# A change to a kernel

A Trainium2 kernel in raw Bass. Each change is traced through the code before it is run; then its result is given, and at the end why.

## The reference

~~~python
import numpy as np
import jax
import jax.numpy as jnp
def _softmax(x, axis=-1):
    return jax.nn.softmax(x, axis=axis)
def _gelu(x):
    return jax.nn.gelu(x, approximate=True)
def _silu(x):
    return jax.nn.silu(x)
def _sigmoid(x):
    return jax.nn.sigmoid(x)
def _layernorm(x, axis=-1, eps=1e-05):
    m = jnp.mean(x, axis=axis, keepdims=True)
    v = jnp.var(x, axis=axis, keepdims=True)
    return (x - m) / jnp.sqrt(v + eps)
def _scatter_add(tgt, idx, src, axis=0):
    return tgt.at[idx].add(src)
def _segment_sum(src, seg, n):
    return jax.ops.segment_sum(src, seg, n)
kernel_name = 'mk_xattn_ffn_d1_seqx_r4_2a9f97'
def setup_inputs(seed: int=0):
    np.random.seed(seed)
    _w = jnp.asarray
    def _rec_inputs():
        import jax
        import jax.numpy as jnp
        _rk = jax.random.key(seed)
        x = 0.5 + 0.2887 * jax.random.normal(jax.random.fold_in(_rk, 1), (4, 512, 512), jnp.float32)
        _lenS = 512 - jax.random.randint(jax.random.fold_in(_rk, 7), (4,), 0, max(1, 512 // 4) + 1, jnp.int32)
        _lenS2 = 512 - jax.random.randint(jax.random.fold_in(_rk, 8), (4,), 0, max(1, 512 // 4) + 1, jnp.int32)
        _ctx_512P = jax.random.normal(jax.random.fold_in(_rk, 11), (4, 16, 128), jnp.float32)
        _ctx_512c = jax.random.dirichlet(jax.random.fold_in(_rk, 511), 0.3 * jnp.ones((16,), jnp.float32), (4, 512))
        _ctx_512t = jnp.einsum('bsk,bkd->bsd', _ctx_512c, _ctx_512P)
        _ctx_512t = _ctx_512t * jax.lax.rsqrt(jnp.mean(jnp.square(_ctx_512t)) + 1e-12) * 0.953939
        ctx_512 = -0.000392918 + 0.999932 * (_ctx_512t + 0.3 * jax.random.normal(jax.random.fold_in(_rk, 611), (4, 512, 128), jnp.float32))
        return (x, ctx_512)
    x, ctx_512 = _rec_inputs()
    def _L0_xattn_setup():
        import jax, jax.numpy as jnp
        import numpy as np
        B, N, D = (16, 512, 128)
        H = 4
        TOP_K_RATIO = 0.3
        key = jax.random.key(seed)
        k1, k2, k3, k4 = jax.random.split(key, 4)
        h = jax.random.normal(k1, (B, N, D), dtype=jnp.float32)
        adj_raw = jax.random.uniform(k2, (B, N, N), dtype=jnp.float32)
        lim = 1.0 / np.sqrt(D)
        Wq = jax.random.uniform(k3, (D, D), minval=-lim, maxval=lim, dtype=jnp.float32)
        Wk = jax.random.uniform(k4, (D, D), minval=-lim, maxval=lim, dtype=jnp.float32)
        gamma_raw = jnp.float32(-0.85)
        return {'h': h, 'adj_raw': adj_raw, 'Wq': Wq, 'Wk': Wk, 'gamma_raw': gamma_raw}
    _L0_xattn_all = _L0_xattn_setup()
    _L0_xattn_in = {k: v for k, v in _L0_xattn_all.items() if k in ('Wq', 'Wk', 'gamma_raw')}
    del _L0_xattn_all
    def _L0_ffn_setup():
        import jax, jax.numpy as jnp
        import numpy as np
        B, S, H, I, E, TOP_K, NS = (2, 512, 512, 352, 8, 2, 2)
        SI = I * NS
        INIT = 0.02
        key = jax.random.key(seed)
        ks = jax.random.split(key, 9)
        f32 = jnp.float32
        return {'hidden_states': jax.random.normal(ks[0], (B, S, H), f32), 'router_w': jax.random.normal(ks[1], (E, H), f32) * INIT, 'gate_w': jax.random.normal(ks[2], (E, H, I), f32) * INIT, 'up_w': jax.random.normal(ks[3], (E, H, I), f32) * INIT, 'down_w': jax.random.normal(ks[4], (E, I, H), f32) * INIT, 's_gate_w': jax.random.normal(ks[5], (H, SI), f32) * INIT, 's_gate_b': jnp.zeros((SI,), f32), 's_up_w': jax.random.normal(ks[6], (H, SI), f32) * INIT, 's_up_b': jnp.zeros((SI,), f32), 's_down_w': jax.random.normal(ks[7], (SI, H), f32) * INIT, 's_down_b': jnp.zeros((H,), f32)}
    _L0_ffn_all = _L0_ffn_setup()
    _L0_ffn_in = {k: v for k, v in _L0_ffn_all.items() if k in ('router_w', 'gate_w', 'up_w', 'down_w', 's_gate_w', 's_gate_b', 's_up_w', 's_up_b', 's_down_w', 's_down_b')}
    del _L0_ffn_all
    return {'x': x, 'ctx_512': ctx_512, 'L0_xattn_Wq': _L0_xattn_in['Wq'], 'L0_xattn_Wk': _L0_xattn_in['Wk'], 'L0_xattn_gamma_raw': _L0_xattn_in['gamma_raw'], 'L0_ffn_router_w': _L0_ffn_in['router_w'], 'L0_ffn_gate_w': _L0_ffn_in['gate_w'], 'L0_ffn_up_w': _L0_ffn_in['up_w'], 'L0_ffn_down_w': _L0_ffn_in['down_w'], 'L0_ffn_s_gate_w': _L0_ffn_in['s_gate_w'], 'L0_ffn_s_gate_b': _L0_ffn_in['s_gate_b'], 'L0_ffn_s_up_w': _L0_ffn_in['s_up_w'], 'L0_ffn_s_up_b': _L0_ffn_in['s_up_b'], 'L0_ffn_s_down_w': _L0_ffn_in['s_down_w'], 'L0_ffn_s_down_b': _L0_ffn_in['s_down_b']}
def reference(x, ctx_512, L0_xattn_Wq, L0_xattn_Wk, L0_xattn_gamma_raw, L0_ffn_router_w, L0_ffn_gate_w, L0_ffn_up_w, L0_ffn_down_w, L0_ffn_s_gate_w, L0_ffn_s_gate_b, L0_ffn_s_up_w, L0_ffn_s_up_b, L0_ffn_s_down_w, L0_ffn_s_down_b):
    import jax
    import jax.numpy as jnp
    def _L0_xattn_ref(h, adj_raw, Wq, Wk, gamma_raw):
        import jax, jax.numpy as jnp
        import numpy as np
        B, N, D = (16, 512, 128)
        H = 4
        TOP_K_RATIO = 0.3
        b, n, dm = h.shape
        d = dm // H
        Q = (h @ Wq.T).reshape(b, n, H, d).transpose(0, 2, 1, 3)
        K = (h @ Wk.T).reshape(b, n, H, d).transpose(0, 2, 1, 3)
        sim = jnp.einsum('bhnd,bhmd->bnm', Q, K) / (jnp.sqrt(jnp.float32(d)) * H)
        k = max(1, int(n * TOP_K_RATIO))
        topk_vals = jax.lax.top_k(sim, k)[0]
        threshold = topk_vals[:, :, -1:]
        sparse_mask = (sim >= threshold).astype(sim.dtype)
        A_learned = jax.nn.sigmoid(sim) * sparse_mask
        A_learned = (A_learned + jnp.swapaxes(A_learned, -1, -2)) * 0.5
        gamma = jax.nn.sigmoid(gamma_raw)
        return (1.0 - gamma) * adj_raw + gamma * A_learned
    def _L0_ffn_ref(hidden_states, router_w, gate_w, up_w, down_w, s_gate_w, s_gate_b, s_up_w, s_up_b, s_down_w, s_down_b):
        import jax, jax.numpy as jnp
        import numpy as np
        B, S, H, I, E, TOP_K, NS = (2, 512, 512, 352, 8, 2, 2)
        SI = I * NS
        INIT = 0.02
        b, s, h = hidden_states.shape
        x = hidden_states.reshape(-1, h)
        T = x.shape[0]
        num_experts = router_w.shape[0]
        logits = x @ router_w.T
        probs = jax.nn.softmax(logits.astype(jnp.float32), axis=-1)
        topk_w, topk_idx = jax.lax.top_k(probs, TOP_K)
        topk_w = topk_w / jnp.sum(topk_w, axis=-1, keepdims=True)
        combine = jnp.zeros((T, num_experts), probs.dtype)
        combine = combine.at[jnp.arange(T)[:, None], topk_idx].add(topk_w)
        def expert_step(acc, ws):
            gw, uw, dw, ce = ws
            out = jax.nn.silu(x @ gw) * (x @ uw) @ dw
            return (acc + ce[:, None].astype(out.dtype) * out, None)
        moe_out, _ = jax.lax.scan(expert_step, jnp.zeros_like(x), (gate_w, up_w, down_w, combine.T))
        shared = jax.nn.silu(x @ s_gate_w + s_gate_b) * (x @ s_up_w + s_up_b) @ s_down_w + s_down_b
        return (moe_out + shared).reshape(b, s, h)
    x = x + _L0_xattn_ref(ctx_512, _layernorm(x, axis=-1), L0_xattn_Wq, L0_xattn_Wk, L0_xattn_gamma_raw)
    x = x + _L0_ffn_ref(_layernorm(x, axis=-1), L0_ffn_router_w, L0_ffn_gate_w, L0_ffn_up_w, L0_ffn_down_w, L0_ffn_s_gate_w, L0_ffn_s_gate_b, L0_ffn_s_up_w, L0_ffn_s_up_b, L0_ffn_s_down_w, L0_ffn_s_down_b)
    return x
_drawn_inputs = setup_inputs
def setup_inputs(seed=0):
    import zlib
    import numpy as np
    out = dict(_drawn_inputs(seed))
    spreads = {'L0_ffn_s_gate_b': (0.0, 0.681),
     'L0_ffn_s_up_b': (0.0, 0.681),
     'L0_ffn_s_down_b': (0.0, 0.1)}
    factors = {}
    for name, (base, spread) in spreads.items():
        noise = np.random.default_rng([zlib.crc32(name.encode()), seed]).standard_normal(out[name].shape)
        drawn = base * np.exp(spread * noise) if base else spread * noise
        out[name] = jnp.asarray(drawn.astype(out[name].dtype))
    for name, factor in factors.items():
        out[name] = (out[name] * factor).astype(out[name].dtype)
    return out
~~~

## The kernel

This version passes the check below. Parts that the changes do not touch are left out, as marked.

~~~python
from contextlib import ExitStack
import concourse.bass as bass
from concourse import mybir
F32 = mybir.dt.float32
F16 = mybir.dt.float16
I32 = mybir.dt.int32
U32 = mybir.dt.uint32
ALU = mybir.AluOpType
ACT = mybir.ActivationFunctionType
AX = mybir.AxisListType
P = 128
NB, S, D = 4, 512, 512
TB = S // P
NT = NB * TB
T = NB * S
C = 128
KD = D // P
E, TOPK = 8, 2
I = 352
SI = 704
# ... lines 21 to 29 left out
XS, WS, HS = 16.0, 64.0, 4.0
XW = XS * WS
HW = HS * WS
# ... lines 33 to 35 left out
SH_TAIL = SI - 5 * P
SH_ZERO = [0, 0, 0, 0, 0, P - SH_TAIL]
DC, SC = len(DOWN_ROWS), len(SH_ROWS)
GU = 2 * I
GU_HI, GU_LO = 0, KD * GU
DN_HI, DN_LO = 2 * KD * GU, 2 * KD * GU + DC * D
EW = DN_LO + DC * D
# ... lines 43 to 45 left out
BLOCKS = T * TOPK // P + E - 1
SURE = 33
HEAD_BLOCKS = 21
GROUP = 8
TABLE_AT = {3: (0, 8), 4: (8, 16), 5: (16, 2 * NT)}
PLACES = 4
# ... lines 52 to 57 stand in the diff
        g, u = 2 * c * SI, (2 * c + 1) * SI
        units.append(([("s_gate", None, c * P, 0, SI)], SG_HI + g, SG_LO + g, SI, 0))
        units.append(([("s_up", None, c * P, 5 * P, SH_TAIL), ("s_up", None, c * P, 0, 5 * P)], SG_HI + u, SG_LO + u, SI, 0))
    for q in range(SC):
        units.append(([("s_down", None, SH_ROWS[q], 0, D)], SD_HI + q * D, SD_LO + q * D, D, SH_ZERO[q]))
# ... lines 63 to 72 left out
PER_EXPERT = KD + DC
RANKED = EARLY + SC
# ... lines 75 to 81 stand in the diff
assert sum(SECOND_AT) + BLOCK_UNITS * HEAD_BLOCKS == len(UNITS) - SECOND
assert all(sum(SECOND_AT) + BLOCK_UNITS * min(4 * r - 1, HEAD_BLOCKS) >= PER_EXPERT * r for r in range(1, E))
def place_of(n):
    return (n - RANKED) % PLACES
def stage_counts():
    at, out = [0] * PLACES, []
# ... lines 88 to 95 left out
def build(nc, x, ctx_in, wq, wk, gamma, router, gate, up, down, s_gate, s_gate_b, s_up, s_up_b, s_down, s_down_b,
          out, xn_dram):
    es = ExitStack()
    def sb(name, shape, dt=F32):
        return es.enter_context(nc.sbuf_tensor(name, shape, dt))
    def sem(name):
        return es.enter_context(nc.semaphore(name))
    def staged(n):
        cols = UNITS[n][3]
        if n < RANKED:
            at = 3 * EW + 2 * SI * n
            return W[:, at:at + 2 * cols].bitcast(F32), d_early[n]
# ... lines 108 to 110 left out
        return simf[:, (place - 2) * SI:(place - 2) * SI + cols], d_stage[place]
    dram = {"gate": gate, "up": up, "down": down, "s_gate": s_gate, "s_up": s_up, "s_down": s_down}
# ... lines 113 to 120 stand in the diff
    xT = sb("xT", [P, 2, KD, S], F16)
    hS = sb("hS", [P, 2, SC, S], F16)
    sgt = sb("sgt", [P, 2, S])
    stage = sb("stage", [P, 2, SI])
    below = sb("below", [P, S])
    sdb = sb("sdb", [1, 2, D], F16)
# ... lines 127 to 143 left out
    over = sb("over", [P, TB])
# ... lines 145 to 153 left out
    spare = sb("spare", [P, 1])
    lg = sb("lg", [P, NT, E])
# ... lines 156 to 166 stand in the diff
    ys = W[:, 2 * EW:2 * EW + TB * 2 * D].bitcast(F32).rearrange("p (t d) -> p t d", t=TB)
    sigB = W[:, 2 * EW + TB * 2 * D:2 * EW + TB * 2 * D + 4 * S].bitcast(F32).rearrange("p (t s) -> p t s", t=2)
    sigs = [sigA[:, 0, :], sigA[:, 1, :], sigB[:, 0, :], sigB[:, 1, :]]
    ylasts = [ylast[:, 0, :], ylast[:, 1, :], xb[:, 0, :], xb[:, 1, :]]
# ... lines 171 to 176 left out
    def rv(at, n):
        return rt[:, at:at + n]
    iota = rv(0, P)
    io8 = rv(128, 8)
    tokn = rv(892, 2 * NT)
    ef = rv(152, 2 * NT).rearrange("p (k g) -> p k g", k=2)
    wtn = rv(184, 2 * NT)
    wt = wtn.rearrange("p (g k) -> p k g", k=2)
    sel = rv(216, 2 * NT * E).rearrange("p (k g e) -> p k g e", k=2, g=NT)
    slotr = rv(472, NT * E).rearrange("p (g e) -> p g e", g=NT)
    prod = below[:, 0:2 * NT * E].rearrange("p (k g e) -> p k g e", k=2, g=NT)
    posn = rv(600, 2 * NT)
    pos = posn.rearrange("p (g k) -> p k g", k=2)
# ... lines 190 to 197 stand in the diff
    first = rv(816, E)
    k128 = rv(832, 16)
    dumf = rv(848, 1)
    base_f = rv(849, BLOCKS)
    used_f = rv(849 + BLOCKS, 1)
    key = rv(924, E)
    sorted_key = rv(932, E)
    above_ = rv(940, E * E).rearrange("p (e f) -> p e f", e=E)
    order = rv(1004, E)
    selsum = ysh[:, 0, 0:64].bitcast(F16)
    upper = ysh[:, 0, 64:128].bitcast(F16)
# ... lines 209 to 216 stand in the diff
    used_i = sb("used_i", [P, 1], I32)
    used = used_i[0:1, :]
    gidx = sb("gidx", [P, 2], I32)
    sidx = sb("sidx", [P, 2], I32)
    above = below[:, :].bitcast(mybir.dt.uint8).rearrange("p (t s) -> p t s", t=TB)
    signs = sb("signs", [P, ACT_TILES, S // 2], mybir.dt.uint16)[:, :, :].rearrange("p a s -> p (a s)").bitcast(mybir.dt.int8).rearrange("p (a s) -> p a s", a=ACT_TILES)
    bank = [es.enter_context(nc.psum_tensor(f"bank{i}", [P, 512], F32)) for i in range(8)]
    d_w = sem("d_w")
    d_in = sem("d_in")
    d_early = [sem(f"d_early{i}") for i in range(RANKED)]
    d_ctx = sem("d_ctx")
# ... lines 228 to 233 stand in the diff
    d_xg = [sem(f"d_xg{i}") for i in range(2)]
    d_sc = [sem(f"d_sc{i}") for i in range(2)]
    s_const = sem("s_const")
    s_zero = sem("s_zero")
# ... lines 238 to 249 left out
    s_A = sem("s_A")
# ... lines 251 to 257 left out
    s_badr = sem("s_badr")
# ... lines 259 to 282 left out
    s_wt = sem("s_wt")
    s_sel = sem("s_sel")
    s_rank = sem("s_rank")
    s_oneh = sem("s_oneh")
    s_tabp = sem("s_tabp")
    s_route = sem("s_route")
    s_x2ps = sem("s_x2ps")
    s_x2 = sem("s_x2")
# ... lines 291 to 294 left out
    s_h2hi = sem("s_h2hi")
    s_h2lo = sem("s_h2lo")
# ... lines 297 to 306 stand in the diff
        sp.dma_start(below[:, C:2 * C], wk).then_inc(d_w, 16)
        sp.dma_start(kT[:, :].rearrange("p (t c) -> p t c", t=TB), ctx_in[0].rearrange("(t p) c -> p t c", p=P)).then_inc(d_ctx, 16)
        def load(n):
            place, loaded = staged(n)
            at = 0
            for name, _, row, col, cols in UNITS[n][0]:
                sp.dma_start(place[:, at:at + cols], dram[name][row:row + P, col:col + cols]).then_inc(loaded, 16)
                at += cols
        def load_x(b):
            if b > 1:
                sp.wait_ge(s_nlo, TB * (b - 1))
            sp.dma_start(xs[b % 2][:, :, :], x[b].rearrange("(t p) d -> p t d", p=P)).then_inc(d_x[b % 2], 16)
# ... lines 319 to 321 left out
        sp.dma_start(gam[:, 0:1], gamma.to_broadcast([P, 1])).then_inc(d_in, 16)
        sp.dma_start(ysh[0:E, 0, :], router).then_inc(d_in, 16)
        sp.dma_start(ysh[0:1, 1, :], s_down_b).then_inc(d_in, 16)
        for n, v in enumerate((s_gate_b, s_up_b)):
            for q in range(SC):
                if n == 0 and q == SC - 1:
                    sp.dma_start(bias[0:SH_TAIL, n, q:q + 1], v[5 * P:SI, :]).then_inc(d_in, 16)
                else:
                    sp.dma_start(bias[:, n, q:q + 1], v[SH_ROWS[q]:SH_ROWS[q] + P, :]).then_inc(d_in, 16)
        for n in range(EARLY_DVE, RANKED):
            load(n)
        def load_ranked(n, expert):
            last = n - PLACES
            if last >= SECOND:
                sp.wait_ge(s_wloD, EARLY_DVE + last - SECOND + 1)
            elif last >= RANKED:
                sp.wait_ge(s_wlo, last - EARLY + 1)
            place, loaded = staged(n)
            at = 0
            for name, _, row, _, cols in UNITS[n][0]:
                src = dram[name][bass.ds(expert, 1), row:row + P, :].rearrange("o p i -> p (o i)")
                sp.dma_start(place[:, at:at + cols], src).then_inc(loaded, 16)
                at += cols
        def load_context(b):
            sp.wait_ge(s_sim, TB * b)
# ... lines 347 to 353 stand in the diff
                load_context(b + 1)
            for t in range(TB):
                g = TB * b + t
                sp.wait_ge(s_x1, g + 1)
                sp.dma_start(out[g * P:(g + 1) * P, :], xs[b % 2][:, t, :]).then_inc(d_x1, 16)
            if b == 0:
                load_x(1)
# ... lines 361 to 367 stand in the diff
        for r in range(E):
            expert = sp.value_load(order[0:1, r:r + 1].bitcast(I32), min_val=0, max_val=E - 1)
            for n in range(RANKED + r * PER_EXPERT, RANKED + (r + 1) * PER_EXPERT):
                load_ranked(n, expert)
        sp.wait_ge(d_x1, 16 * NT)
        for i in range(TB):
            sp.wait_ge(d_xn[i], 16 * NB)
        sp.wait_ge(d_zero, 32)
    @block.gpsimd
    def _(pool):
        chain = [0]
        def link(ins):
            chain[0] += 1
            ins.then_inc(s_pool, 1)
            pool.wait_ge(s_pool, chain[0])
        link(pool.memset(ident[:, :], 0.0))
        pool.affine_select(out=ident[:, :], in_=ident[:, :], compare_op=ALU.not_equal, fill=1.0, base=0,
                           pattern=[[-1, P]], channel_multiplier=1).then_inc(s_const, 1)
        pool.wait_ge(s_const, 1)
        pool.tensor_copy(ident16[:, :], ident[:, :]).then_inc(s_const, 1)
        pool.iota(rank8[:, :], [[1, 8]], base=1, channel_multiplier=0, allow_small_or_imprecise_dtypes=True).then_inc(s_const, 1)
        pool.memset(pw[:, 1, :], -0.5)
        pool.memset(target[:, 0:TB - ACT_TILES], MIDDLE)
        pool.memset(target[:, TB - ACT_TILES:TB], 2 * MIDDLE - S).then_inc(s_const, 1)
        pool.wait_ge(s_const, 4)
        units = iter(range(EARLY, SECOND))
        def early_lo(n):
# ... lines 395 to 398 left out
            pool.tensor_tensor(W[:, lo:lo + cols], st, W[:, hi:hi + cols], ALU.subtract).then_inc(s_elo, 1)
# ... lines 400 to 417 left out
        def split_some(k):
            for _ in range(k):
                split_lo(next(units))
# ... lines 421 to 423 left out
        def add_shared(b, t, src):
            g = TB * b + t
            pool.wait_ge(s_y, g + 1)
            pool.wait_ge(d_x1, 16 * TB * (b + 1))
            pool.dma_start(out[g * P:(g + 1) * P, :], src, accum_op=ALU.add).then_inc(d_y[t], 16)
        def xn_lo(b, t):
# ... lines 430 to 435 stand in the diff
                for n in range(EARLY_DVE, 5):
                    early_lo(n)
            power(3 * b + 1)
            if b == 1:
                split_some(SC - 2)
# ... lines 441 to 444 left out
            pool.partition_all_reduce(bad[:, 1:2], bad[:, 0:1], P, bass.bass_isa.ReduceOp.max).then_inc(s_badr, 1)
# ... lines 446 to 450 left out
                xn_lo(b, 3)
            if b + 1 < NB:
# ... lines 453 to 487 stand in the diff
            ins.then_inc(s, 1)
            pool.wait_ge(s, v)
            pool.sem_inc(s_held, 1)
        split_some(PER_EXPERT)
        pool.wait_ge(s_route, 1)
# ... lines 493 to 510 stand in the diff
            for i in range(2):
                pool.wait_ge(d_sc[i], 16 * ((j + 2 - i) // 2))
                pool.wait_ge(d_xg[i], 16 * ((min(j + 3, BLOCKS - 1) + 2 - i) // 2))
        run_blocks(pool, used, step, finish)
    @block.scalar
    def _(act):
        loads = iter(range(EARLY, len(UNITS)))
        def split_hi(n):
# ... lines 519 to 525 left out
            act.activation(W[:, hi:hi + cols], place, ACT.Copy, scale=WS).then_inc(s_whi, 1)
        def split_some(k):
            for _ in range(k):
                split_hi(next(loads))
# ... lines 530 to 532 left out
        def early_hi(n):
# ... lines 534 to 536 left out
            act.activation(W[:, hi:hi + cols], place, ACT.Copy, scale=WS).then_inc(s_ehi, 1)
        def small_inputs():
# ... lines 539 to 541 left out
            act.activation(sdb[0:1, 0, :], ysh[0:1, 1, :], ACT.Copy, scale=HW).then_inc(s_wTc, 1)
            act.activation(gam[:, 1:2], gam[:, 0:1], ACT.Sigmoid).then_inc(s_gam, 1)
        def context_T(b):
            act.wait_ge(s_cT, 2 * b + 1)
            act.activation(qT[:, :], bank[0][:, :], ACT.Copy).then_inc(s_cTc, 1)
        def proj(b):
            act.wait_ge(s_cT, 2 * b + 2)
            act.activation(qT[:, :], bank[0][:, :], ACT.Copy).then_inc(s_cTc, 1)
            act.activation(kT[:, :], bank[1][:, :], ACT.Copy).then_inc(s_cTc, 1)
# ... lines 551 to 557 left out
        def sig_scores(b, t):
            g = TB * b + t
            act.wait_ge(s_simc, g + 1)
            if b:
                act.wait_ge(s_A, g - TB + 1)
# ... lines 563 to 578 left out
        def xn_hi(b, t):
            g = TB * b + t
            act.wait_ge(s_xn, g + 1)
            if b:
                act.wait_ge(d_xn[t], 16 * b)
                act.wait_ge(s_xnT, g - TB + 1)
            act.activation(xn[:, t, 0:D], xs[b % 2][:, t, :], ACT.Copy).then_inc(s_nhi, 1)
        def x_T(b, t):
# ... lines 587 to 590 left out
            act.activation(xT[:, :, :, t * P:(t + 1) * P].rearrange("p s c t -> p (s c) t"),
                           bank[2 + t % 2][:, :].bitcast(F16).rearrange("p (c t) -> p c t", c=2 * KD), ACT.Copy).then_inc(s_xT, 1)
# ... lines 593 to 602 left out
        def shared_out(b, t, dst):
            g = TB * b + t
            act.wait_ge(s_yps, g + 1)
            if 0 < b < NB - 1:
                act.wait_ge(d_y[t], 16 * b)
            act.activation(dst, bank[4 + t][:, :], ACT.Copy, scale=1.0 / HW).then_inc(s_y, 1)
# ... lines 609 to 677 left out
        shared_out(NB - 2, 3, ys[:, 3, :])
        for q in range(SC):
            sh_sig(NB - 1, q)
            if q == 0:
                act.wait_ge(s_top2, 1)
# ... lines 683 to 695 stand in the diff
        def routed_sig(j, p):
            act.wait_ge(s_gu2, j + 1)
# ... lines 698 to 703 left out
        def routed_y(j, m, p):
            act.wait_ge(s_y2ps, j + 1)
            if isinstance(j, int) and j < 2:
                act.wait_ge(d_y[2 + p], 16 * NB)
            else:
                act.wait_ge(d_sc[p], 16 * m)
            act.activation(y2[:, p, :], bank[2 + p][:, :], ACT.Copy, scale=wcol[:, bass.ds(j, 1)]).then_inc(s_y2, 1)
        def step(j, m, p, fetch=True):
# ... lines 712 to 721 stand in the diff
            routed_h(j, j % 2)
            routed_y(j, j // 2, j % 2)
        run_blocks(act, used, step, finish)
    @block.tensor
    def _(pe):
        pe.wait_ge(s_const, 1)
        pe.wait_ge(d_w, 32)
        pe.transpose(bank[0][:, 0:C], below[:, 0:C], ident[:, :])
        pe.transpose(bank[0][:, C:2 * C], below[:, C:2 * C], ident[:, :]).then_inc(s_wT, 1)
# ... lines 731 to 746 left out
        def proj(b):
            pe.wait_ge(s_cTc, 3 * b + 1)
            pe.matmul(bank[0][:, :], wqT[:, :], qT[:, :], start=True, stop=True)
            pe.matmul(bank[1][:, :], wkT[:, :], qT[:, :], start=True, stop=True).then_inc(s_cT, 1)
        def scores(b, t):
# ... lines 752 to 759 left out
            pe.matmul(bank[t % 2][:, :], qT[:, t * P:(t + 1) * P], kT[:, :], start=True, stop=True).then_inc(s_sim, 1)
        def transpose_A(b, t):
            g = TB * b + t
            if t == 0:
                pe.wait_ge(s_A, TB * (b + 1))
# ... lines 765 to 794 left out
        def shared_up(b, q):
# ... lines 796 to 805 left out
            for w in range(2 if q < SC - 1 else 1):
                o = bank[4 + 2 * (q % 2) + w][:, :]
                for c in range(KD):
                    at = (2 * c + w) * SI + q * P + w * SH_TAIL
# ... lines 810 to 825 left out
        def shared_down(b, t):
            down_part(b, t, range(SC), True)
# ... lines 828 to 841 left out
        def rank():
            pe.wait_ge(s_sel, 1)
            pe.wait_ge(s_const, N_CONST)
# ... lines 845 to 850 left out
            for g in range(NT):
                last = pe.matmul(bank[3][:, 0:E], ones16, selsum[:, g * E:(g + 1) * E], start=(g == 0), stop=(g == NT - 1))
            last.then_inc(s_rank, 1)
        def table(n0, n1):
            for n in range(n0, n1):
                if n % GROUP == 0:
# ... lines 857 to 865 stand in the diff
            scores(0, t)
        transpose_router()
# ... lines 868 to 907 left out
        def routed_x(j, m, p):
            pe.wait_ge(d_xg[p], 16 * (m + 1))
            if isinstance(j, int) and j == 0:
                pe.wait_ge(s_route, 1)
            else:
                pe.wait_ge(s_x2, j)
# ... lines 914 to 916 left out
            last.then_inc(s_x2ps, 1)
        def routed_up(j, p, at):
            pe.wait_ge(s_x2, j + 1)
# ... lines 920 to 956 left out
        def step(j, m, p, fetch=True):
            first_block = isinstance(j, int) and j == 0
# ... lines 959 to 962 left out
            at = where(j)
            if not isinstance(j, int):
                pe.wait_ge(s_wloD, EARLY_DVE + (E - 1) * PER_EXPERT)
            elif j == 0:
                pe.wait_ge(s_wlo, SECOND - EARLY)
# ... lines 968 to 977 stand in the diff
        run_blocks(pe, used, step, finish)
    @block.vector
    def _(dve):
        chain = [0]
        def link(ins):
# ... lines 983 to 989 stand in the diff
                dve.wait_ge(s_ehi, n + 1)
            else:
                dve.wait_ge(s_whi, n - EARLY + 1)
            last = dve.scalar_tensor_tensor(W[:, lo:lo + cols], staged(n)[0], WS, W[:, hi:hi + cols], ALU.mult, ALU.subtract)
# ... lines 994 to 1000 left out
        dve.wait_ge(s_const, 4)
        def small_parts():
# ... lines 1003 to 1006 left out
            dve.scalar_tensor_tensor(sdb[0:1, 1, :], ysh[0:1, 1, :], HW, sdb[0:1, 0, :], ALU.mult, ALU.subtract).then_inc(s_rw, 1)
# ... lines 1008 to 1015 left out
        def variance(src, n, eps, wait=True, tiles=range(TB)):
# ... lines 1017 to 1020 left out
            dve.tensor_scalar(pw[:, 0, :], mv[:, :, 1], eps, None, ALU.add).then_inc(s_var, 1)
# ... lines 1022 to 1108 left out
        def threshold_check(b):
            dve.wait_ge(s_badr, b + 1)
# ... lines 1111 to 1114 left out
            with dve.If(missed > 0):
                for t in range(TB):
                    at = (TB * b + t) * per_tile
                    dve.tensor_copy(below[:, :], sim[:, t, :]).then_inc(s_fall, 1)
                    dve.wait_ge(s_fall, at + 1)
                    with dve.Fori(0, rounds) as r:
                        dve.max(top[:, t, :], below[:, :]).then_inc(s_fall, 1)
                        dve.wait_ge(s_fall, 2 * r + (at + 2))
                        dve.sem_inc(s_held, 1)
                        dve.match_replace(below[:, :], top[:, t, :], below[:, :], -3e38).then_inc(s_fall, 1)
                        dve.wait_ge(s_fall, 2 * r + (at + 3))
                    dve.max(top[:, t, :], below[:, :]).then_inc(s_fall, 1)
                    dve.wait_ge(s_fall, at + per_tile - 1)
                    dve.tensor_copy(thr[:, t:t + 1], top[:, t, KTH - 8 * rounds - 1:KTH - 8 * rounds]).then_inc(s_fall, 1)
            with dve.Else():
                dve.sem_inc(s_fall, TB * per_tile)
            dve.wait_ge(s_fall, (b + 1) * TB * per_tile)
        def layer_norm_x(b):
# ... lines 1133 to 1135 left out
            dve.tensor_scalar(aff[:, 0, :], aff[:, 0, :], 1.0, None, ALU.add).then_inc(s_aff, 1)
        def mask(b):
            for t in range(TB):
                g = TB * b + t
                dve.wait_ge(s_sigA, g + 1)
                dve.scalar_tensor_tensor(sim[:, t, :], sim[:, t, :], thr[:, t:t + 1], sigs[t], ALU.is_ge,
                                         ALU.mult).then_inc(s_A, 1)
        def residual(b):
            dve.wait_ge(s_A, TB * (b + 1))
# ... lines 1145 to 1150 left out
            for t in range(TB):
                g = TB * b + t
                dve.wait_ge(s_AT, g + 1)
                dve.scalar_tensor_tensor(xs[b % 2][:, t, :], bank[AT_BANK[t]][:, :], gam[:, 3:4], xs[b % 2][:, t, :], ALU.mult,
                                         ALU.add).then_inc(s_x1, 1)
            dve.wait_ge(s_x1, TB * (b + 1))
        def normalise(b):
# ... lines 1158 to 1164 left out
            for t in range(TB):
                dve.tensor_scalar(xs[b % 2][:, t, :], xs[b % 2][:, t, :], rstd[:, t:t + 1], aff[:, 1, t:t + 1], ALU.mult,
                                  ALU.add).then_inc(s_xn, 1)
# ... lines 1168 to 1184 left out
        def shared_hidden(b, q, last_lo=True):
# ... lines 1186 to 1191 left out
            dve.scalar_tensor_tensor(sgt[rows, q % 2, :], ups[rows, :], biasS[rows, 1, q:q + 1], sgt[rows, q % 2, :],
                                     ALU.add, ALU.mult).then_inc(s_t2, 1)
# ... lines 1194 to 1215 left out
        dve.wait_ge(s_const, N_CONST)
# ... lines 1217 to 1220 left out
        dve.tensor_tensor(selsum.rearrange("p (g e) -> p g e", g=NT), sel[:, 0, :, :], sel[:, 1, :, :], ALU.add).then_inc(s_sel, 1)
# ... lines 1222 to 1235 left out
        link(dve.scalar_tensor_tensor(slotr, first.rearrange("p (o e) -> p o e", o=1).to_broadcast([P, NT, E]), float(P),
                                      bank[2][:, 0:NT * E].rearrange("p (g e) -> p g e", g=NT), ALU.mult, ALU.add))
        for k in range(2):
            last = dve.tensor_tensor(prod[:, k, :, :], sel[:, k, :, :], slotr, ALU.mult)
        link(last)
        link(dve.tensor_reduce(pos, prod, AX.X, ALU.add))
# ... lines 1242 to 1261 stand in the diff
        link(dve.tensor_reduce(base_f, blkc, AX.X, ALU.add))
        dve.tensor_reduce(used_f, ends, AX.X, ALU.max)
        link(dve.tensor_scalar(base_f, base_f, float(E - 1), float(EW), ALU.min, ALU.mult))
        dve.tensor_copy(used_i[:, :], used_f)
        dve.tensor_copy(wbase[:, :], base_f)
        for q in range(2, SC):
            shared_hidden(last_b, q)
# ... lines 1269 to 1282 stand in the diff
            if not (isinstance(j, int) and j < 2):
                dve.wait_ge(s_h2ps, j - 1)
# ... lines 1285 to 1290 left out
        def step(j, m, p, fetch=True):
            first_block = isinstance(j, int) and j == 0
            if not first_block:
# ... lines 1294 to 1302 stand in the diff
                weight_lo(next(later))
        later_weights(4)
        routed_x(0, 0)
        later_weights(sum(SECOND_AT) - 4)
# ... lines 1307 to 1327 left out
def kernel(**inputs):
# ... lines 1329 to 1332 left out
    shapes = {
        "x": (NB, S, D), "ctx_512": (NB, S, C), "L0_xattn_Wq": (C, C), "L0_xattn_Wk": (C, C),
        "L0_xattn_gamma_raw": (1, 1), "L0_ffn_router_w": (E, D), "L0_ffn_gate_w": (E, D, I), "L0_ffn_up_w": (E, D, I),
        "L0_ffn_down_w": (E, I, D), "L0_ffn_s_gate_w": (D, SI), "L0_ffn_s_gate_b": (SI, 1), "L0_ffn_s_up_w": (D, SI),
        "L0_ffn_s_up_b": (SI, 1), "L0_ffn_s_down_w": (SI, D), "L0_ffn_s_down_b": (1, D),
    }
    arrays, args = {}, []
    for name, shape in shapes.items():
# ... lines 1341 to 1347 stand in the diff
~~~

## The check

Each version is built for the chip and then run in the instruction-level simulator with its race detector on. The run must end, and the outputs must be finite and agree with the reference within bounds. A version can fail by a data race, a semaphore race, a deadlock, NaN or inf, wrong values, a read of memory that it has not written, or a refusal by the build. The simulator fills memory that was never written with NaN and refuses most reads of bytes that still belong to an earlier tile.

## Change 1, to the kernel above

~~~diff
--- before.py
+++ after.py
@@ -52,6 +52,8 @@
 AT_BANK = [2, 3, 0, 1]
 CONTEXT_AT, PROJ_AT = 2, 3
 DUMMY = T
+BCOLS = BLOCKS + BLOCKS % 2
+ROW = 2 * D + 4
 def weight_units():
     units = []
     for c in range(KD):
@@ -75,7 +77,7 @@
 SECOND = RANKED + PER_EXPERT
 LATE = RANKED + (E - 2) * PER_EXPERT
 LAST = LATE + PER_EXPERT
-FIRST_AT = [0, 0, 3, 2, 1, 1, 0]
+FIRST_AT = [0, 2, 3, 2, 0, 0, 0]
 SECOND_AT = [2, 2, 2, 1]
 BLOCK_UNITS = 2
 assert sum(FIRST_AT) == PER_EXPERT
@@ -113,8 +115,9 @@
     W = sb("W", [P, E * EW], F16)
     sim = sb("sim", [P, TB, S])
     sigA = sb("sigA", [P, 2, S])
-    qT = sb("qT", [P, S])
-    kT = sb("kT", [P, S])
+    rows_a = sb("rows_a", [P, ROW // 2])
+    rows_b = sb("rows_b", [P, ROW // 2])
+    qT, kT = rows_a[:, 0:S], rows_b[:, 0:S]
     xb = sb("xb", [P, TB, D])
     ylast = sb("ylast", [P, 2, D])
     ysh = sb("ysh", [P, 2, D])
@@ -156,11 +159,11 @@
     mx = sb("mx", [P, NT, 8])
     mxi = sb("mxi", [P, NT, 8], U32)
     simf = sim[:, :, :].rearrange("p a b -> p (a b)")
-    oneh = W[:, 3 * EW:3 * EW + 4 * NT * P].bitcast(F32).rearrange("p (a b) -> p a b", a=2 * NT)
-    marks = W[:, 4 * EW:4 * EW + 12 * NT * BLOCKS].bitcast(F32)
-    valh = marks[:, 0:4 * NT * BLOCKS].rearrange("p (a k b) -> p a k b", a=2 * NT, k=2)
-    eqh = marks[:, 4 * NT * BLOCKS:6 * NT * BLOCKS].rearrange("p (a b) -> p a b", a=2 * NT)
-    xg = [t[:, :].bitcast(F16) for t in (qT, kT)]
+    oneh = W[:, 3 * EW:3 * EW + 2 * NT * P].rearrange("p (a b) -> p a b", a=2 * NT)
+    marks = W[:, 4 * EW:4 * EW + 4 * NT * BCOLS]
+    valh, eqh = (marks[:, s * 2 * NT * BCOLS:(s + 1) * 2 * NT * BCOLS].rearrange("p (a b) -> p a b", a=2 * NT) for s in range(2))
+    xrow = [rows_a, rows_b]
+    xg = [t[:, :].bitcast(F16) for t in xrow]
     xn = W[:, EW:EW + TB * 2 * D].rearrange("p (t d) -> p t d", t=TB)
     xe = W[:, EW + TB * 2 * D:EW + TB * 4 * D].bitcast(F32).rearrange("p (t d) -> p t d", t=TB)
     xs = [xe, xb]
@@ -190,8 +193,10 @@
     posi = rv(632, 2 * NT).bitcast(I32)
     lowi = rv(664, 2 * NT).bitcast(I32)
     higi = rv(696, 2 * NT).bitcast(I32)
-    lowf = rv(728, 2 * NT)
-    higf = rv(760, 2 * NT)
+    low16 = rv(728, NT).bitcast(F16)
+    hig16 = rv(744, NT).bitcast(F16)
+    tok16 = rv(760, NT).bitcast(F16)
+    iota16 = below[:, 256:256 + P // 2].bitcast(F16)
     cnt = rv(792, E)
     nblk = rv(800, E)
     ends = rv(808, E)
@@ -209,8 +214,11 @@
     ones16 = ysh[:, 0, 128:192].bitcast(F16)
     cmp16 = ysh[:, 0, 192:320].rearrange("p (e k) -> p e k", e=E)
     blkc = ysh[:, 1, 0:BLOCKS * E].rearrange("p (j e) -> p j e", j=BLOCKS)
-    tab = ysh[:, 1, 320:320 + 2 * BLOCKS].rearrange("p (k j) -> p k j", k=2)
-    zer = ysh[:, 1, 400:400 + BLOCKS]
+    tab = ysh[:, 1, 312:312 + 2 * BCOLS].rearrange("p (k j) -> p k j", k=2)
+    rown = ysh[:, 1, 392:392 + BLOCKS]
+    zer = ysh[:, 1, 431:431 + BLOCKS]
+    choice = ysh[:, 0, 320:320 + 2 * BLOCKS].rearrange("p (k j) -> p k j", k=2)
+    second = sb("second", [P, 2])
     wcol = sb("wcol", [P, BLOCKS])
     idx = sb("idx", [P, BLOCKS], I32)
     wbase = sb("wbase", [P, BLOCKS], I32)
@@ -228,6 +236,7 @@
     d_x = [sem(f"d_rows{i}") for i in range(2)]
     d_x1 = sem("d_x1")
     d_zero = sem("d_zero")
+    d_wt = sem("d_wt")
     d_xn = [sem(f"d_xn{i}") for i in range(TB)]
     d_y = [sem(f"d_y{i}") for i in range(TB)]
     d_stage = [sem(f"d_stage{i}") for i in range(PLACES)]
@@ -297,10 +306,11 @@
     s_y2ps = sem("s_y2ps")
     s_y2 = sem("s_y2")
     s_gi = sem("s_gi")
+    s_wsel = sem("s_wsel")
     s_held = sem("s_held")
     s_si = sem("s_si")
     block = es.enter_context(nc.Block())
-    N_CONST = 10
+    N_CONST = 11
     @block.sync
     def _(sp):
         sp.dma_start(below[:, 0:C], wq).then_inc(d_w, 16)
@@ -347,7 +357,7 @@
             sp.dma_start(kT[:, :].rearrange("p (t c) -> p t c", t=TB), ctx_in[b].rearrange("(t p) c -> p t c", p=P)).then_inc(d_ctx, 16)
         load_context(1)
         sp.wait_ge(s_zero, 1)
-        sp.dma_start(xn_dram[DUMMY:DUMMY + P, :], ylast[:, 0, :].bitcast(F16)).then_inc(d_zero, 16)
+        sp.dma_start(xn_dram[DUMMY:DUMMY + P, :], ylast[:, :, :].rearrange("p a d -> p (a d)")[:, 0:ROW // 2]).then_inc(d_zero, 16)
         sp.dma_start(out[DUMMY:DUMMY + P, :], ylast[:, 0, :]).then_inc(d_zero, 16)
         for b in range(NB):
             if 0 < b < NB - 1:
@@ -361,7 +371,7 @@
             for t in range(TB):
                 g = TB * b + t
                 sp.wait_ge(s_nlo, g + 1)
-                sp.dma_start(xn_dram[g * P:(g + 1) * P, :], xn[:, t, :]).then_inc(d_xn[t], 16)
+                sp.dma_start(xn_dram[g * P:(g + 1) * P, 0:D], xn[:, t, :].bitcast(F32)).then_inc(d_xn[t], 16)
             if b + 2 < NB:
                 load_x(b + 2)
         sp.wait_ge(s_order, 1)
@@ -430,6 +440,20 @@
             g = TB * b + t
             pool.wait_ge(s_nhi, g + 1)
             pool.tensor_tensor(xn[:, t, D:2 * D], xs[b % 2][:, t, :], xn[:, t, 0:D], ALU.subtract).then_inc(s_nlo, 1)
+        def routing_constants():
+            link(pool.memset(upper, 1.0))
+            pool.memset(ones16, 1.0)
+            pool.affine_select(out=upper, in_=upper, compare_op=ALU.is_gt, fill=0.0, base=0, pattern=[[1, P]],
+                               channel_multiplier=-1).then_inc(s_const, 1)
+            pool.wait_ge(s_A, NT)
+            pool.iota(io8, [[1, E]], base=0, channel_multiplier=0, allow_small_or_imprecise_dtypes=True).then_inc(s_const, 1)
+            pool.iota(k128, [[P, 16]], base=0, channel_multiplier=0, allow_small_or_imprecise_dtypes=True).then_inc(s_const, 1)
+            pool.iota(iota, [[1, P]], base=0, channel_multiplier=0, allow_small_or_imprecise_dtypes=True).then_inc(s_const, 1)
+            pool.iota(tokn.rearrange("p (g k) -> p g k", k=2), [[P, NT], [0, 2]], base=1, channel_multiplier=1, allow_small_or_imprecise_dtypes=True).then_inc(s_const, 1)
+            pool.iota(dumf, [[0, 1]], base=DUMMY + 1, channel_multiplier=1, allow_small_or_imprecise_dtypes=True).then_inc(s_const, 1)
+            pool.wait_ge(s_badr, NB)
+            pool.wait_ge(s_const, N_CONST - 3)
+            pool.tensor_copy(iota16, iota).then_inc(s_const, 1)
         for b in range(NB):
             if b == 0:
                 power(0)
@@ -453,35 +477,26 @@
                 power(3 * b + 3)
             if b:
                 xn_lo(b, 3)
+            if b == NB - 1:
+                routing_constants()
             if b:
                 for t in range(TB):
                     add_shared(b - 1, t, ys[:, t, :])
             if b == 0:
                 split_some(2)
-        pool.wait_ge(s_A, NT)
-        pool.iota(iota, [[1, P]], base=0, channel_multiplier=0, allow_small_or_imprecise_dtypes=True).then_inc(s_const, 1)
-        pool.iota(io8, [[1, E]], base=0, channel_multiplier=0, allow_small_or_imprecise_dtypes=True).then_inc(s_const, 1)
-        pool.iota(tokn.rearrange("p (g k) -> p g k", k=2), [[P, NT], [0, 2]], base=1, channel_multiplier=1, allow_small_or_imprecise_dtypes=True).then_inc(s_const, 1)
-        pool.iota(k128, [[P, 16]], base=0, channel_multiplier=0, allow_small_or_imprecise_dtypes=True).then_inc(s_const, 1)
-        pool.iota(dumf, [[0, 1]], base=DUMMY + 1, channel_multiplier=1, allow_small_or_imprecise_dtypes=True).then_inc(s_const, 1)
-        for i in range(TB):
-            pool.wait_ge(d_y[i], 16 * (NB - 1))
-        link(pool.memset(upper, 1.0))
-        pool.memset(ones16, 1.0)
-        pool.affine_select(out=upper, in_=upper, compare_op=ALU.is_gt, fill=0.0, base=0, pattern=[[1, P]],
-                           channel_multiplier=-1).then_inc(s_const, 1)
         def gather(j, p):
             link2(pool.tensor_copy(gidx[:, p:p + 1], idx[:, bass.ds(j, 1)]), s_gi, j + 1)
-            pool.indirect_dma_start(out=xg[p], out_offset=None, in_=xn_dram,
+            pool.indirect_dma_start(out=xrow[p][:, :], out_offset=None, in_=xn_dram,
                                     in_offset=bass.IndirectOffsetOnAxis(ap=gidx[:, p:p + 1], axis=0)).then_inc(d_xg[p], 16)
         def scatter(j, m, p):
+            link2(pool.tensor_copy(sidx[:, p:p + 1], idx[:, bass.ds(j, 1)]), s_si, j + 1)
             if isinstance(j, int) and j == 0:
                 for i in range(TB):
                     pool.wait_ge(d_y[i], 16 * NB)
             pool.wait_ge(s_y2, j + 1)
             if not (isinstance(j, int) and j == 0):
                 pool.wait_ge(d_sc[1 - p], 16 * (m + 1) if p else 16 * m)
-            link2(pool.tensor_copy(sidx[:, p:p + 1], idx[:, bass.ds(j, 1)]), s_si, j + 1)
+            pool.sem_inc(s_held, 1)
             pool.indirect_dma_start(out=out, out_offset=bass.IndirectOffsetOnAxis(ap=sidx[:, p:p + 1], axis=0),
                                     in_=y2[:, p, :], in_offset=None, compute_op=ALU.add).then_inc(d_sc[p], 16)
         def link2(ins, s, v):
@@ -493,18 +508,20 @@
         for i in range(TB):
             pool.wait_ge(d_xn[i], 16 * NB)
         pool.wait_ge(d_zero, 32)
+        pool.wait_ge(d_wt, 16)
         gather(0, 0)
         gather(1, 1)
         for t in range(TB - 1):
             add_shared(NB - 1, t, ylasts[t])
-        pool.wait_ge(s_x2ps, 1)
+        pool.wait_ge(s_x2, 1)
         gather(2, 0)
-        add_shared(NB - 1, TB - 1, ylasts[TB - 1])
         def step(j, m, p, fetch=True):
             if fetch:
-                pool.wait_ge(s_x2ps, j + 2)
+                pool.wait_ge(s_x2, j + 2)
                 gather(j + 3, 1 - p)
-            if not (isinstance(j, int) and j == 0):
+            if isinstance(j, int) and j == 0:
+                add_shared(NB - 1, TB - 1, ylasts[TB - 1])
+            else:
                 scatter(j - 1, m if p else m - 1, 1 - p)
         def finish(j):
             scatter(j, j // 2, j % 2)
@@ -683,13 +700,19 @@
                 act.activation(wt[:, 0, :], wt[:, 1, :], ACT.Sigmoid, scale=1.0 / XW).then_inc(s_wt, 1)
                 act.wait_ge(s_wt, 1)
                 act.activation(wt[:, 1, :], wt[:, 1, :], ACT.Sigmoid, scale=-1.0 / XW).then_inc(s_wt, 1)
+                act.wait_ge(s_wt, 2)
+                for i in range(TB):
+                    act.wait_ge(d_xn[i], 16 * NB)
+                act.dma_start(xn_dram[0:T, D:ROW // 2].rearrange("(g p) c -> p g c", p=P),
+                              wtn.rearrange("p (g c) -> p g c", c=2)).then_inc(d_wt, 16)
             sh_hi(NB - 1, q)
             split_some(FIRST_AT[q])
         act.wait_ge(s_xnT, NT)
         for i in range(TB):
             act.wait_ge(d_xn[i], 16 * NB)
         for t in range(TB):
-            shared_out(NB - 1, t, ylasts[t])
+            if t < TB - 1:
+                shared_out(NB - 1, t, ylasts[t])
             if t == 0:
                 split_some(FIRST_AT[SC])
             split_some(SECOND_AT[t])
@@ -712,10 +735,13 @@
             first_block = isinstance(j, int) and j == 0
             if not first_block:
                 routed_h(j - 1, 1 - p)
-            if isinstance(j, int) and j < HEAD_BLOCKS:
+            if isinstance(j, int) and 0 < j < HEAD_BLOCKS:
                 split_some(BLOCK_UNITS)
             routed_sig(j, p)
-            if not first_block:
+            if first_block:
+                split_some(BLOCK_UNITS)
+                shared_out(NB - 1, TB - 1, ylasts[TB - 1])
+            else:
                 routed_y(j - 1, m if p else m - 1, 1 - p)
         act.wait_ge(s_route, 1)
         def finish(j):
@@ -857,9 +883,8 @@
                     pe.wait_ge(s_oneh, n // GROUP + 1)
                 if n == 0:
                     pe.wait_ge(s_lgc, NB)
-                pe.matmul(bank[0][:, 0:2 * BLOCKS], oneh[:, n, :],
-                          valh[:, n, :, :].rearrange("p k b -> p (k b)"),
-                          start=(n == 0), stop=(n == 2 * NT - 1)).then_inc(s_tabp, 1)
+                pe.matmul(bank[n % 2][:, 0:BCOLS], oneh[:, n, :], valh[:, n, :],
+                          start=(n < 2), stop=(n >= 2 * NT - 2)).then_inc(s_tabp, 1)
         context_T(0)
         proj(0)
         for t in range(TB):
@@ -968,10 +993,11 @@
             elif j % 4 == 0 and j < HEAD_BLOCKS:
                 pe.wait_ge(s_wloD, EARLY_DVE + j // 4 * PER_EXPERT)
             routed_up(j, p, at)
-            if not first_block:
+            if first_block:
+                shared_down(NB - 1, TB - 1)
+            else:
                 routed_down(j - 1, 1 - p, where(j - 1))
         routed_x(0, 0, 0)
-        shared_down(NB - 1, TB - 1)
         def finish(j):
             routed_hT(j, j % 2)
             routed_down(j, j % 2, where(j))
@@ -983,7 +1009,7 @@
             chain[0] += 1
             ins.then_inc(s_chain, 1)
             dve.wait_ge(s_chain, chain[0])
-        dve.memset(ylast[:, 0, :], 0.0).then_inc(s_zero, 1)
+        dve.memset(ylast[:, :, :], 0.0).then_inc(s_zero, 1)
         def weight_lo(n):
             src, hi, lo, cols, zero = UNITS[n]
             if n < EARLY:
@@ -1242,20 +1268,19 @@
         link(dve.tensor_copy(posi, posn))
         dve.tensor_scalar(lowi, posi, P - 1, None, ALU.bitwise_and)
         link(dve.tensor_scalar(higi, posi, P.bit_length() - 1, None, ALU.logical_shift_right))
-        dve.tensor_copy(lowf, lowi)
-        link(dve.tensor_copy(higf, higi))
+        dve.tensor_copy(tok16, tokn)
+        dve.tensor_copy(low16, lowi)
+        link(dve.tensor_copy(hig16, higi))
         def one_hots(q):
             at = slice(GROUP * q, GROUP * (q + 1))
             def over(row, m):
                 return row[:, at].rearrange("p (n o) -> p n o", o=1).to_broadcast([P, GROUP, m])
             def each(row, m):
                 return row[:, 0:m].rearrange("p (o b) -> p o b", o=1).to_broadcast([P, GROUP, m])
-            link(dve.tensor_tensor(eqh[:, at, :], each(iota, BLOCKS), over(higf, BLOCKS), ALU.is_equal))
-            dve.tensor_tensor(oneh[:, at, :], each(iota, P), over(lowf, P), ALU.is_equal)
-            dve.tensor_tensor(valh[:, at, 0, :], eqh[:, at, :], over(tokn, BLOCKS), ALU.mult)
-            dve.tensor_tensor(valh[:, at, 1, :], eqh[:, at, :], over(wtn, BLOCKS), ALU.mult).then_inc(s_oneh, 1)
+            link(dve.tensor_tensor(eqh[:, at, :], each(iota16, BCOLS), over(hig16, BCOLS), ALU.is_equal))
+            dve.tensor_tensor(oneh[:, at, :], each(iota16, P), over(low16, P), ALU.is_equal)
+            dve.tensor_tensor(valh[:, at, :], eqh[:, at, :], over(tok16, BCOLS), ALU.mult).then_inc(s_oneh, 1)
         shared_hidden(last_b, 1)
-        dve.wait_ge(s_wt, 2)
         one_hots(0)
         link(dve.tensor_tensor(blkc, iota[:, 0:BLOCKS].rearrange("p (j o) -> p j o", o=1).to_broadcast([P, BLOCKS, E]),
                                ends.rearrange("p (o e) -> p o e", o=1).to_broadcast([P, BLOCKS, E]), ALU.is_ge))
@@ -1269,14 +1294,23 @@
             if q < SC - 1:
                 one_hots(q - 1)
         dve.wait_ge(s_tabp, 2 * NT)
-        link(dve.tensor_copy(tab, bank[0][:, 0:2 * BLOCKS].rearrange("p (k j) -> p k j", k=2)))
-        link(dve.tensor_scalar(zer, tab[:, 0, :], 0.0, dumf, ALU.is_equal, ALU.mult))
-        dve.tensor_scalar(wcol[:, :], tab[:, 1, :], 1.0 / HW, None, ALU.mult)
-        dve.scalar_tensor_tensor(idx[:, :], tab[:, 0, :], -1.0, zer, ALU.add, ALU.add).then_inc(s_route, 1)
+        dve.tensor_copy(tab[:, 0, :], bank[0][:, 0:BCOLS])
+        link(dve.tensor_copy(tab[:, 1, :], bank[1][:, 0:BCOLS]))
+        dve.tensor_scalar(choice[:, 1, :], tab[:, 1, 0:BLOCKS], 0.0, 1.0 / HW, ALU.is_gt, ALU.mult)
+        link(dve.tensor_tensor(rown, tab[:, 0, 0:BLOCKS], tab[:, 1, 0:BLOCKS], ALU.add))
+        dve.tensor_scalar(choice[:, 0, :], choice[:, 1, :], -1.0, 1.0 / HW, ALU.mult, ALU.add)
+        link(dve.tensor_scalar(zer, rown, 0.0, dumf, ALU.is_equal, ALU.mult))
+        dve.scalar_tensor_tensor(idx[:, :], rown, -1.0, zer, ALU.add, ALU.add).then_inc(s_route, 1)
         def routed_x(j, p):
             dve.wait_ge(s_x2ps, j + 1)
             if not (isinstance(j, int) and j < 2):
                 dve.wait_ge(s_gu2, j - 1)
+            weights = xrow[p][:, D:ROW // 2]
+            dve.tensor_tensor(second[:, p:p + 1], weights[:, 1:2], choice[:, 1, bass.ds(j, 1)], ALU.mult).then_inc(s_wsel, 1)
+            dve.wait_ge(s_wsel, j + 1)
+            dve.sem_inc(s_held, 1)
+            dve.scalar_tensor_tensor(wcol[:, bass.ds(j, 1)], weights[:, 0:1], choice[:, 0, bass.ds(j, 1)], second[:, p:p + 1],
+                                     ALU.mult, ALU.add)
             dve.tensor_copy(xT2[:, p, :, :, :].rearrange("p s c t -> p (s c t)").bitcast(F32), bank[0][:, :]).then_inc(s_x2, 1)
         def routed_hidden(j, p):
             dve.wait_ge(s_sig2, j + 1)
@@ -1294,9 +1328,11 @@
                 routed_h(j - 1, 1 - p)
             if first_block or not (isinstance(j, int) and j == BLOCKS - 1):
                 routed_x(j + 1, 1 - p)
-            if isinstance(j, int) and j < HEAD_BLOCKS:
+            if isinstance(j, int) and 0 < j < HEAD_BLOCKS:
                 later_weights(BLOCK_UNITS)
             routed_hidden(j, p)
+            if first_block:
+                later_weights(BLOCK_UNITS)
         later = iter(range(SECOND, len(UNITS)))
         def later_weights(k):
             for _ in range(k):
@@ -1341,7 +1377,7 @@
         arrays[name + "_in"] = np.ascontiguousarray(inputs[name]).reshape(shape)
         args.append(nc.dram_tensor(name + "_in", shape, F32, kind="ExternalInput").ap())
     out = nc.dram_tensor("out_dram", (T + P, D), F32, kind="ExternalOutput").ap()
-    xn_dram = nc.dram_tensor("xn_dram", (T + P, 2 * D), mybir.dt.float16, kind="Internal").ap()
+    xn_dram = nc.dram_tensor("xn_dram", (T + P, ROW // 2), F32, kind="Internal").ap()
     build(nc, *args, out, xn_dram)
     r = run_bass_kernel_spmd(nc, [arrays], core_ids=[0])
     return r.results[0]["out_dram"][:T].reshape(NB, S, D)
~~~

### Trace

1. Hunks in order.
   - `BCOLS`=40 and `ROW`=1028 are new.
   - `FIRST_AT` is [0,2,3,2,0,0,0].
   - qT and kT become views of `rows_a` and `rows_b` [P,514].
   - `oneh`, `valh`, `eqh` become fp16 in W.
   - `low16`, `hig16`, `tok16` go in rt, `iota16` in `below`.
   - `tab`, `rown`, `zer`, `choice` go in ysh; `second`, `d_wt`, `s_wsel` are new; `N_CONST`=11.
   - SP writes 514-wide dummy rows and x rows in columns 0:512.
   - Pool constants move into the b=3 trip, and the `d_y` waits before `upper` go.
   - Gathers fill `xrow`, `sidx` is copied earlier, and gathers wait on `s_x2`.
   - ACT stores the weights by DMA. Tile 15's `shared_out`, `shared_down` and `add_shared` move into block 0.
   - The table uses banks 0 and 1. DVE builds `wcol` per block. Block 0's weight splits move later.

2. Do the layouts fit? BLOCKS=32+7=39. `low16`, `hig16`, `tok16` take 16 fp32 words each: 728-743, 744-759, 760-775, below `cnt` at 792. In ysh half 1, `blkc` ends at 312, `tab` at 392, `rown` at 431, `zer` at 470. In half 0, `cmp16` ends at 320 and `choice` takes 320-397. `prod` takes `below` 0-255 and `iota16` 256-319. All are disjoint. The tensors' own sizes grow by 24 bytes, padding aside; the total cannot be formed.

3. Is fp16 exact? `tokn` peaks at 1920+127+1=2048, which fp16 holds exactly. High parts reach 38 and low parts 127. The one-hot products have one nonzero term, summed in fp32. Values close.

4. The table: n=0 starts bank 0, n=1 starts bank 1, and n=30 and 31 stop them. `s_tabp` reaches 32. n orders as (g k), so bank 1 holds second choices. `choice[1]` is (tab1>0)/HW and `choice[0]` is 1/HW minus that. The stored row puts `wtn` (g c) at row g*128+p, columns 512 and 513, so the selection is right. An empty slot gives rown=0 and idx=-1+DUMMY+1+p, a dummy row whose 514 columns are zero.

5. Constants: `s_const` is 4 before; `upper` makes 5, io8 6, k128 7, iota 8, tokn 9, dumf 10, iota16 11. The wait `N_CONST - 3` is 8, which covers iota, and each core runs its instructions in turn. Could `iota16` meet the fallback that uses `below` in `threshold_check(3)`? `pool.wait_ge(s_A, NT)` follows DVE's mask(3), which comes after `dve.wait_ge(s_fall, ...)`. Ordered.

6. `upper` is written before the `s_A` wait. The router and s_down_b readers of ysh ran in trip 0; `xn_lo(3, 3)` waits `s_nhi` 16, far behind them. Other ysh users in left-out lines cannot be checked.

7. ACT's store: `act.wait_ge(s_wt, 2)` precedes it, and Pool's `d_wt` 16 precedes the gathers. Can its `d_xn` waits lock? They need `s_nlo` 16, reached by `xn_lo(3, 3)` before `routing_constants`. No cycle. `FIRST_AT[1]`=2 needs `s_order`. No printed line from the `slotr` link to `shared_hidden(last_b, 1)` increments it, so it is evidently raised in the left-out lines before, and ACT's earlier split does not block it.

8. Gathers: `gather(2, 0)` waits `s_x2` 1 and `gather(3, 1)` waits 2. `s_x2` is raised by the copy after both weight reads, so the slot is free. A middle trip j=10 waits 12 before gather 13 refills block 11's slot. `wcol` column j is written before `s_x2` j+1, which PE needs before ACT's `routed_y(j)`. `s_wsel` j+1 covers `second`.

9. `sidx` is copied before the `d_sc` wait. Block 2 rewrites `sidx[0]` while scatter 0 might read it? `scatter(1)` already waited `d_sc[0]` 16. The same holds later, since scatter j-1 always waited for j-2.

10. Block 0 order: PE runs `routed_up(0)`, then `shared_down(3, 3)` into bank 7; ACT runs sig, units 28 and 29, then `shared_out`; Pool runs gather 3, then `add_shared` 15. Units 28 and 29 need places freed by 24 and 25, already split by DVE. No printed cycle. The bank waits inside `routed_up` are left out.

11. What did the removed `pool.wait_ge(d_y[i], 16 * (NB - 1))` order? `ys` is W[2*EW : 2*EW+4096], the source of `add_shared(2, t, ys[:, t, :])`. Expert order 2 goes into the same slice from unit 28. Before the change, `d_y` 48 preceded the `s_const` increment of `upper`, DVE waited `N_CONST`, raised `s_route`, and ACT waited `s_route` before block 0. So the DMA reads of ys came before unit 28's writes.

12. Is another path left? `shared_out` waits `d_y` only for `0 < b < NB - 1`, so 16*2 at most, which covers batch 1. Pool waits `d_y` next in `scatter(0)`, and ACT in `routed_y(0)`, both in step 1. Unit 28 is written in step 0, right after `routed_sig(0)`. Its chain is `s_gu2` 1, `s_x2` 1, `d_xg[0]` 16, `gather(0, 0)`, and before that Pool waits `d_xn`, `d_zero`, `d_wt`, none being `d_y`.

13. Does the gather's completion imply that the earlier add finished reading ys? Both are on Pool's queue, but the Trainium skill's DMA page says nothing orders DMAs across the 16 engines and that the completion semaphore is the ordering available. The gather is no substitute.

14. Overlap: unit 28's high part covers 2*EW+0..703, inside ys tile 0 (0..1023); unit 29 reaches tile 1. DVE's low parts start at 2*EW+2816, inside tiles 2 and 3. ACT thus writes bytes whose reading DMA for batch 2 has no printed wait. `split_hi`'s own waits are partly left out, so one there could close this; none is printed.

15. Forecast: arithmetic, layouts and gather slots hold. The one fault on printed lines is the lost order between the batch-2 accumulating DMAs out of ys and the weight writes of block 0, an access race for the detector. The left-out `split_hi` lines and bank waits are the remaining uncertainty.

Verdict before the run: it fails with a data race (chance of passing: 46 in 100).

### Result

The version passed the check. It also gave the right result on a Trainium2 chip.

## Why change 1 passed

A near version produced NaN or inf:

~~~text
NonfiniteError: sigA has 123 nan elements, 1.50146484375%
~~~

From that version to this one (the hunks that bear on the fault; 2 others are left out):

~~~diff
--- before.py
+++ after.py
@@ -163,5 +163,6 @@
     marks = W[:, 4 * EW:4 * EW + 4 * NT * BCOLS]
     valh, eqh = (marks[:, s * 2 * NT * BCOLS:(s + 1) * 2 * NT * BCOLS].rearrange("p (a b) -> p a b", a=2 * NT) for s in range(2))
-    xg = [t[:, :].bitcast(F16) for t in (rows_a, rows_b)]
+    xrow = [rows_a, rows_b]
+    xg = [t[:, :].bitcast(F16) for t in xrow]
     xn = W[:, EW:EW + TB * 2 * D].rearrange("p (t d) -> p t d", t=TB)
     xe = W[:, EW + TB * 2 * D:EW + TB * 4 * D].bitcast(F32).rearrange("p (t d) -> p t d", t=TB)
@@ -486,5 +487,5 @@
         def gather(j, p):
             link2(pool.tensor_copy(gidx[:, p:p + 1], idx[:, bass.ds(j, 1)]), s_gi, j + 1)
-            pool.indirect_dma_start(out=xg[p], out_offset=None, in_=xn_dram,
+            pool.indirect_dma_start(out=xrow[p][:, :], out_offset=None, in_=xn_dram,
                                     in_offset=bass.IndirectOffsetOnAxis(ap=gidx[:, p:p + 1], axis=0)).then_inc(d_xg[p], 16)
         def scatter(j, m, p):
@@ -703,6 +704,6 @@
                 for i in range(TB):
                     act.wait_ge(d_xn[i], 16 * NB)
-                act.dma_start(xn_dram[0:T, 2 * D:ROW].rearrange("(g p) c -> p g c", p=P),
-                              wtn.bitcast(F16).rearrange("p (g c) -> p g c", c=4)).then_inc(d_wt, 16)
+                act.dma_start(xn_dram[0:T, D:ROW // 2].rearrange("(g p) c -> p g c", p=P),
+                              wtn.rearrange("p (g c) -> p g c", c=2)).then_inc(d_wt, 16)
             sh_hi(NB - 1, q)
             split_some(FIRST_AT[q])
@@ -883,6 +884,5 @@
                 if n == 0:
                     pe.wait_ge(s_lgc, NB)
-                at = n % 2 * BCOLS
-                pe.matmul(bank[0][:, at:at + BCOLS], oneh[:, n, :], valh[:, n, :],
+                pe.matmul(bank[n % 2][:, 0:BCOLS], oneh[:, n, :], valh[:, n, :],
                           start=(n < 2), stop=(n >= 2 * NT - 2)).then_inc(s_tabp, 1)
         context_T(0)
@@ -1295,8 +1295,9 @@
                 one_hots(q - 1)
         dve.wait_ge(s_tabp, 2 * NT)
-        link(dve.tensor_copy(tab, bank[0][:, 0:2 * BCOLS].rearrange("p (k j) -> p k j", k=2)))
-        dve.tensor_scalar(choice[:, 1, :], tab[:, 1, 0:BLOCKS], 0.0, None, ALU.is_gt)
+        dve.tensor_copy(tab[:, 0, :], bank[0][:, 0:BCOLS])
+        link(dve.tensor_copy(tab[:, 1, :], bank[1][:, 0:BCOLS]))
+        dve.tensor_scalar(choice[:, 1, :], tab[:, 1, 0:BLOCKS], 0.0, 1.0 / HW, ALU.is_gt, ALU.mult)
         link(dve.tensor_tensor(rown, tab[:, 0, 0:BLOCKS], tab[:, 1, 0:BLOCKS], ALU.add))
-        dve.tensor_scalar(choice[:, 0, :], choice[:, 1, :], -1.0, 1.0, ALU.mult, ALU.add)
+        dve.tensor_scalar(choice[:, 0, :], choice[:, 1, :], -1.0, 1.0 / HW, ALU.mult, ALU.add)
         link(dve.tensor_scalar(zer, rown, 0.0, dumf, ALU.is_equal, ALU.mult))
         dve.scalar_tensor_tensor(idx[:, :], rown, -1.0, zer, ALU.add, ALU.add).then_inc(s_route, 1)
@@ -1305,5 +1306,5 @@
             if not (isinstance(j, int) and j < 2):
                 dve.wait_ge(s_gu2, j - 1)
-            weights = xg[p][:, 2 * D:ROW].bitcast(F32)
+            weights = xrow[p][:, D:ROW // 2]
             dve.tensor_tensor(second[:, p:p + 1], weights[:, 1:2], choice[:, 1, bass.ds(j, 1)], ALU.mult).then_inc(s_wsel, 1)
             dve.wait_ge(s_wsel, j + 1)
@@ -1377,5 +1378,5 @@
         args.append(nc.dram_tensor(name + "_in", shape, F32, kind="ExternalInput").ap())
     out = nc.dram_tensor("out_dram", (T + P, D), F32, kind="ExternalOutput").ap()
-    xn_dram = nc.dram_tensor("xn_dram", (T + P, ROW), mybir.dt.float16, kind="Internal").ap()
+    xn_dram = nc.dram_tensor("xn_dram", (T + P, ROW // 2), F32, kind="Internal").ap()
     build(nc, *args, out, xn_dram)
     r = run_bass_kernel_spmd(nc, [arrays], core_ids=[0])
~~~

The easiest place to break is the fp32 routing weights' trip through `xn_dram`. Here `xn_dram` is F32, ACT stores `wtn.rearrange("p (g c) -> p g c", c=2)`, and the gather fills fp32 `xrow[p]`.

The near version stored `wtn.bitcast(F16)`: 128 × 64 = 8192 halves, and 123/8192 is 1.50146484375%, as in the message. Half of them are low fp32 mantissa bits. About 1 in 32 of such patterns has an all-ones fp16 exponent, so about 128 are expected. The name `sigA` implies that `rt` is a view of it (inferred: `rt` peaks near 1012 of 1024 columns). The rule comes from the message: the checker judges elements in the dtype of the view through which they are read, here the fp16 of `wtn.bitcast(F16)` and not the F32 in which `sigA` is declared. A same-dtype byte copy would likely do no harm on a chip (not run).

Two more near-version faults are gone (not run):
- Both table groups began in bank 0. The skill page on PSUM says that n=1's start clears the whole bank's bits, so n=2 overwrites n=0's sums. `bank[n % 2]` prevents this.
- `choice` lacked `1.0 / HW`, so `wcol` was 256 times too large.

The `ys` reuse likely holds through the read order described below.

The trace in hindsight. Step 13 went wrong: "The gather is no substitute." It took a rule about data written by an earlier DMA and applied it to a source being read. The hazard on `ys` is a write after a DMA's read. The skill page on DMA says that within one engine's queue a later descriptor's completion guarantees that earlier ones finished reading. It also says that SWDGE has one queue allocated and that all 16 engines post the increment.

`add_shared(b - 1, t, ys[:, t, :])` precedes `gather(0, 0)` on Pool. Step 12's own chain from `d_xg[0]` 16 to `s_gu2` 1 then orders ACT's unit 28, which the change places after `routed_sig(j, p)` in block 0. Step 11 stands: the removed wait did order those reads. Step 12 is also right that no `d_y` wait remains before unit 28. What falls with step 13 is the race that steps 14 and 15 conclude from it; the passing version has no such fault shown.

Step 4 split the table over banks 0 and 1 without naming the clearing rule that makes this necessary when n=0 and n=1 both start. Step 7 checked the weight store's waits but never its dtype.

To carry over. When a change drops a wait on a DMA that only reads a buffer, check whether a later completion on the same SWDGE queue already proves that the read finished. When fp32 data shares a row with fp16 data, check the dtype of the view through which each DMA or instruction reads it, since this checker rejects NaN patterns by that dtype.
